# A change to a kernel

A Trainium2 kernel in Tile. Each change is traced through the code before it is run; then its result is given, and at the end why.

## The inputs

From the reference program:

~~~python
kernel_name = 'mk_sandwich_d1_jaxref_r2_a9e720'
_drawn_inputs = setup_inputs
def setup_inputs(seed: int=0):
    np.random.seed(seed)
    _w = jnp.asarray
    def _L0_attn_setup():
        import jax, jax.numpy as jnp
        import numpy as np
        H = 16
        W = 128
        NEG = -1000000000.0
        key = jax.random.key(seed)
        k1, k2 = jax.random.split(key)
        x = jax.random.normal(k1, (4, 2048, 512), dtype=jnp.float32)
        w_qkv = jax.random.normal(k2, (512, 1536), dtype=jnp.float32) * 0.02
        return {'x': x, 'w_qkv': w_qkv}
    _L0_attn_in = _L0_attn_setup()
    def _L0_ffn_setup():
        import jax, jax.numpy as jnp
        import numpy as np
        B, S, H, F, E = (8, 1024, 512, 2048, 8)
        INIT_LAMBDA = 0.2
        key = jax.random.key(seed)
        ks = jax.random.split(key, 12)
        std = 0.02
        return {'hidden_states': jax.random.normal(ks[0], (B, S, H), jnp.float32), 'gate_w1': jax.random.normal(ks[1], (H, H), jnp.float32) * 0.01, 'gate_b1': jnp.zeros((H,), jnp.float32), 'gate_w2': jax.random.normal(ks[2], (E, H), jnp.float32) * 0.01, 'gate_b2': jnp.full((E,), INIT_LAMBDA, jnp.float32), 'W1': jax.random.normal(ks[3], (F, H), jnp.float32) * std, 'b1': jax.random.normal(ks[4], (F,), jnp.float32) * std, 'W2': jax.random.normal(ks[5], (H, F), jnp.float32) * std, 'b2': jax.random.normal(ks[6], (H,), jnp.float32) * std, 'TW1': jax.random.normal(ks[7], (E, F, H), jnp.float32) * std, 'Tb1': jax.random.normal(ks[8], (E, F), jnp.float32) * std, 'TW2': jax.random.normal(ks[9], (E, H, F), jnp.float32) * std, 'Tb2': jax.random.normal(ks[10], (E, H), jnp.float32) * std}
    _L0_ffn_in = _L0_ffn_setup()
    _d = {'L0_attn_x': _L0_attn_in['x'], 'L0_attn_w_qkv': _L0_attn_in['w_qkv'], 'L0_ffn_gate_w1': _L0_ffn_in['gate_w1'], 'L0_ffn_gate_b1': _L0_ffn_in['gate_b1'], 'L0_ffn_gate_w2': _L0_ffn_in['gate_w2'], 'L0_ffn_gate_b2': _L0_ffn_in['gate_b2'], 'L0_ffn_W1': _L0_ffn_in['W1'], 'L0_ffn_b1': _L0_ffn_in['b1'], 'L0_ffn_W2': _L0_ffn_in['W2'], 'L0_ffn_b2': _L0_ffn_in['b2'], 'L0_ffn_TW1': _L0_ffn_in['TW1'], 'L0_ffn_Tb1': _L0_ffn_in['Tb1'], 'L0_ffn_TW2': _L0_ffn_in['TW2'], 'L0_ffn_Tb2': _L0_ffn_in['Tb2']}
    _x0 = _d['L0_attn_x']
    _d['L0_attn_x'] = jax.random.normal(jax.random.fold_in(jax.random.key(seed), 1), (4, 2048, 512), dtype=_x0.dtype)
    del _x0
    return _d
def setup_inputs(seed=0):
    import zlib
    import numpy as np
    out = dict(_drawn_inputs(seed))
    spreads = {'L0_ffn_gate_b1': (0.0, 0.737), 'L0_ffn_gate_b2': (0.20000000298023224, 0.2)}
    factors = {'L0_ffn_gate_w1': 3.548, 'L0_ffn_Tb1': 4.153, 'L0_ffn_Tb2': 2.72}
    for name, (base, spread) in spreads.items():
        noise = np.random.default_rng([zlib.crc32(name.encode()), seed]).standard_normal(out[name].shape)
        drawn = base * np.exp(spread * noise) if base else spread * noise
        out[name] = jnp.asarray(drawn.astype(out[name].dtype))
    for name, factor in factors.items():
        out[name] = (out[name] * factor).astype(out[name].dtype)
    return out
~~~

## The kernel

This version passes the check below. Parts that the changes do not touch are left out, as marked.

~~~python
from contextlib import ExitStack
import concourse.bass as bass
import concourse.tile as tile
from concourse import mybir
from concourse.bass import ts
from concourse.masks import make_identity
from concourse._compat import with_exitstack
F32 = mybir.dt.float32
AF = mybir.ActivationFunctionType
ALU = mybir.AluOpType
AX = mybir.AxisListType
PSUM = bass.MemoryType.PSUM
DRAM = bass.MemoryType.DRAM
P = 128
NB, L, D = 4, 2048, 512
H, E = 16, 32
W = 128
NW = L // W
KC = D // P
TB = 512
WB = TB // W
NBLK = L // TB
FF = 2048
NX = 8
FC = FF // P
HX = NX // 2
# ... lines 27 to 29 left out
def sandwich(ctx: ExitStack, tc: tile.TileContext, x, w_qkv, gw1, gb1, gw2, gb2, w1, b1, w2, b2, tw1, tb1, tw2, tb2, out):
    nc = tc.nc
    ctx.enter_context(tc.manual_schedule())
    const = ctx.enter_context(tc.tile_pool(name="const", bufs=1))
    small = ctx.enter_context(tc.tile_pool(name="small", bufs=4))
    mix = ctx.enter_context(tc.tile_pool(name="mix", bufs=2))
    wp = ctx.enter_context(tc.tile_pool(name="wp", bufs=1))
    dram = ctx.enter_context(tc.tile_pool(name="dram", bufs=1, space=DRAM))
    NBK = NB * NBLK
    NWA = NB * NW
    NS = NWA * KC
    HC = FC // 2
    Q = D // 2
    ident = const.tile([P, P], F32, name="ident")
    ones = const.tile([1, P], F32, name="ones")
    mhalf = const.tile([P, 1], F32, name="mhalf")
    g_all = [const.tile([P, NX], F32, name=f"g{b}") for b in range(NB)]
    mb1_all = [const.tile([P, FC], F32, name=f"mb1_{b}") for b in range(NB)]
    gw1_sb = const.tile([P, KC, D], F32, name="gw1_sb")
    gw2_sb = const.tile([P, KC, NX], F32, name="gw2_sb")
    gb1_sb = const.tile([P, KC], F32, name="gb1_sb")
    gb2_row = const.tile([P, NX], F32, name="gb2_row")
    gb2_col = const.tile([NX, 1], F32, name="gb2_col")
    b1_sb = const.tile([P, FC], F32, name="b1_sb")
    tb1_sb = const.tile([P, NX, FC], F32, name="tb1_sb")
    b2_sb = const.tile([1, D], F32, name="b2_sb")
    tb2_sb = const.tile([NX, D], F32, name="tb2_sb")
    x1_d = {W_: dram.tile([P, D], F32, name=f"x1d_{W_}") for W_ in range(NWA)}
    xT_d = {K: dram.tile([P, KC, TB], F32, name=f"xTd_{K}") for K in range(NBK)}
    m1_d = {
        (b, c, i): dram.tile([P, 2, n, Q], F32, name=f"m1d_{b}_{c}_{i}")
        for b in range(NB)
# ... lines 62 to 68 stand in the diff
        st = small.tile([P, 6], F32, tag="st", name=f"st_{tag}")
        nc.vector.bn_stats(st, src)
        mv = small.tile([P, 2], F32, tag="mv", name=f"mv_{tag}")
        nc.vector.bn_aggr(mv, st)
        ve = small.tile([P, 1], F32, tag="ve", name=f"ve_{tag}")
        nc.gpsimd.tensor_scalar(ve, mv[:, 1:2], EPS, None, ALU.add)
        rs = small.tile([P, 1], F32, tag="rs", name=f"rs_{tag}")
        nc.gpsimd.tensor_tensor(rs, ve, mhalf, ALU.pow)
        return mv, rs
# ... lines 78 to 153 stand in the diff
                    lhsT=gw2_sb[:, kc, :],
                    rhs=hm[:, kc : kc + 1],
                    start=(kc == 0),
                    stop=(kc == KC - 1),
# ... lines 158 to 176 stand in the diff
    win = {}
    oT_last = const.tile([P, KC, P], F32, name="oT_last")
    hsum_of = {
        b: const.tile([P, KC, NBLK], F32, name=f"hsum_{b}") for b in range(NB)
    }
    def out_transposes(W_, pt):
        for g in range(KC):
            nc.tensor.transpose(pt[:, g, :], win[W_]["oT"][:, g, :], ident)
    def out_scaled(W_, pt):
        st = win[W_]
        rden = small.tile([P, H], F32, tag="rden", name=f"rden_{W_}")
        nc.vector.reciprocal(rden, st["den"])
        a = st["a"]
        nc.vector.tensor_tensor(
            a.rearrange("p (h e) -> p h e", e=E),
            pt.rearrange("p g (r e) -> p (g r) e", e=E),
            rden.unsqueeze(2).to_broadcast([P, H, E]),
            ALU.mult,
        )
        st["sb"] = stats(a, f"b{W_}")
    def residual(W_):
        st = win[W_]
        x1 = st["x1"]
        normalize(x1, st["a"], st["sb"])
        nc.vector.tensor_tensor(x1, x1, st["x"], ALU.add)
        nc.sync.dma_start(x1_d[W_], x1)
        st["sc"] = stats(x1, f"c{W_}")
    def normed(W_):
        st = win[W_]
        normalize(st["xn2"], st["x1"], st["sc"])
    def xn2_transposes(W_, pt):
        for kc in range(KC):
            nc.tensor.transpose(pt[:, kc, :], win[W_]["xn2"][:, ts(kc, P)], ident)
    def xn2_store(W_, pt):
        K, w = divmod(W_, WB)
        xo = win[W_]["xo"]
        nc.scalar.copy(xo, pt)
        nc.sync.dma_start(xT_d[K][:, :, ts(w, P)], xo)
        del win[W_]
    xT_of, tT_of, w1_of = {}, {}, {}
    def load_block(K):
        xT_of[K] = wp.tile([P, KC, TB], F32, tag="w0", name=f"fxT_{K}")
        nc.sync.dma_start(xT_of[K], xT_d[K])
    def quarters(K):
        xT = xT_of[K]
        return [xT[:, 2 * i : 2 * i + 2, j * Q : (j + 1) * Q] for i in range(2) for j in range(2)]
    def right_sums(K):
        b11, b12, b21, b22 = quarters(K)
        t = tT_of[K] = wp.tile([P, 4, 2, Q], F32, tag="w1", name=f"tT_{K}")
        nc.vector.tensor_tensor(t[:, 0], b12, b11, ALU.subtract)
        nc.vector.tensor_tensor(t[:, 2], b22, b12, ALU.subtract)
        nc.vector.tensor_tensor(t[:, 1], b22, t[:, 0], ALU.subtract)
        nc.vector.tensor_tensor(t[:, 3], b21, t[:, 1], ALU.subtract)
# ... lines 230 to 235 stand in the diff
        ps_s = actx.enter_context(tc.tile_pool(name="ps_s", bufs=2, space=PSUM))
        ps_t = actx.enter_context(tc.tile_pool(name="ps_t", bufs=2, space=PSUM))
        ps_o = actx.enter_context(tc.tile_pool(name="ps_o", bufs=1, space=PSUM))
        ps_m = actx.enter_context(tc.tile_pool(name="ps_m", bufs=1, space=PSUM))
        def load_tile(K, t, tag, bufs):
            b, k = divmod(K, NBLK)
            xt = qkvp.tile([P, D], F32, tag=tag, bufs=bufs, name=f"{tag}_{K}_{t}")
            nc.sync.dma_start(xt, x[b, k * TB + t * P : k * TB + (t + 1) * P])
            return xt
        x_of, xs_of, xn_of, xnT_of, q_of, k_of, v_of, gT_of = {}, {}, {}, {}, {}, {}, {}, {}
        for t in range(WB):
            x_of[0, t] = load_tile(0, t, "x", 4)
        wqkv = [wp.tile([P, KC, D], F32, tag=f"w{i}", name=f"wqkv_{i}") for i in range(3)]
        for i in range(3):
            nc.sync.dma_start(wqkv[i], w_qkv[:, ts(i, D)].rearrange("(k p) o -> p k o", p=P))
        make_identity(nc, ident)
        nc.gpsimd.memset(ones, 1.0)
        nc.gpsimd.memset(mhalf, -0.5)
        def load_rest():
            nc.sync.dma_start(gw1_sb, gw1.rearrange("(k p) o -> p k o", p=P))
            nc.sync.dma_start(gw2_sb, gw2.rearrange("(k p) e -> p k e", p=P))
            nc.sync.dma_start(gb1_sb, gb1)
            nc.sync.dma_start(gb2_row, gb2.rearrange("e o -> o e").to_broadcast([P, NX]))
            nc.sync.dma_start(gb2_col, gb2)
            nc.sync.dma_start(b1_sb, b1)
            nc.sync.dma_start(tb1_sb, tb1)
            nc.sync.dma_start(b2_sb, b2)
            nc.sync.dma_start(tb2_sb, tb2)
        def norm_stats(K, t):
            xs_of[K, t] = stats(x_of[K, t], f"a{K}_{t}")
        def norm_tile(K, t):
            xn = work.tile([P, D], F32, tag="xn", name=f"xn_{K}_{t}")
            normalize(xn, x_of.pop((K, t)), xs_of.pop((K, t)))
            xn_of[K, t] = xn
        def place_tile(K, t, evac):
            if t == 0:
                xnT_of[K] = qkvp.tile([P, KC, TB], F32, tag="xnT", bufs=2, name=f"xnT_{K}")
            pt = ps_t.tile([P, KC, P], F32, tag="pt", name=f"pt_a{K}_{t}")
            xn = xn_of.pop((K, t))
            for kc in range(KC):
                nc.tensor.transpose(pt[:, kc, :], xn[:, ts(kc, P)], ident)
            evac(xnT_of[K][:, :, ts(t, P)], pt)
        def project(K, i, m, pm):
            if m == 0:
                d, name = (q_of, k_of, v_of)[i], "qkv"[i]
                d[K] = qkvp.tile([P, KC, TB], F32, tag=name, name=f"{name}_{K}")
            xnT = xnT_of[K]
            for kc in range(KC):
                if i < 2:
                    l, r = wqkv[i][:, kc, ts(m, P)], xnT[:, kc, :]
                else:
                    l, r = xnT[:, kc, ts(m, P)], wqkv[2][:, kc, :]
                nc.tensor.matmul(pm, lhsT=l, rhs=r, start=(kc == 0), stop=(kc == KC - 1))
        def projected(K, i, m, pm):
            if i == 0:
                nc.scalar.mul(q_of[K][:, m, :], pm, QSCALE)
            elif i == 1:
                nc.vector.tensor_copy(k_of[K][:, m, :], pm)
            else:
                nc.scalar.copy(v_of[K][:, m, :], pm)
        def span_of(W_):
            b, w = divmod(W_, NW)
            lo, hi = max(w - 1, 0), min(w + 1, NW - 1)
            return b * NW + lo, hi - lo + 1
        def open_window(W_):
            win[W_] = {
                "nm": small.tile([P, H], F32, tag="nm", name=f"nm_{W_}"),
                "den": small.tile([P, H], F32, tag="den", name=f"den_{W_}"),
                "pr": {},
                "prT": {},
            }
            if W_ == NWA - 1:
                win[W_]["oT"] = oT_last
                return
            win[W_] |= {
                "a": work.tile([P, D], F32, tag="a", name=f"a_{W_}"),
                "x1": work.tile([P, D], F32, tag="x1", name=f"x1_{W_}"),
                "xn2": work.tile([P, D], F32, tag="xn2", name=f"xn2_{W_}"),
                "oT": work.tile([P, KC, P], F32, tag="oT", name=f"oT_{W_}"),
                "xo": work.tile([P, KC, P], F32, tag="xo", name=f"xo_{W_}"),
                "x": load_tile(W_ // WB, W_ % WB, "xr", 3),
            }
        def scores(i):
            W_, g = divmod(i, KC)
# ... lines 320 to 322 left out
            st = win[W_]
            q = q_of[W_ // WB]
            runs = []
            for kb in sorted({j // WB for j in range(lo, lo + nk)}):
                js = [j for j in range(lo, lo + nk) if j // WB == kb]
                runs.append((kb, js[0] % WB, len(js), (js[0] - lo) * W))
            scs = [ps_s.tile([P, 2, TB], F32, tag="sc", name=f"sc_{i}_{u}") for u in range(2)]
            for r in range(4):
                rows = slice(r * E, (r + 1) * E)
                for kb, j0, nj, col in runs:
                    nc.tensor.matmul(
                        scs[r // 2][:, r % 2, col : col + nj * W],
                        lhsT=q[rows, g, ts(W_ % WB, W)],
                        rhs=k_of[kb][rows, g, j0 * W : (j0 + nj) * W],
# ... lines 337 to 339 left out
            for u in range(2):
                h = g * 4 + u * 2
                nc.vector.tensor_reduce(
                    st["nm"][:, h : h + 2], scs[u][:, :, : nk * W], AX.X, ALU.max, negate=True
                )
            st["sc", g] = scs
        def exponentials(i):
            W_, g = divmod(i, KC)
            nk = span_of(W_)[1]
            st = win[W_]
            scs = st.pop(("sc", g))
            for r in range(4):
                h = g * 4 + r
                pr = work.tile([P, 3 * W], F32, tag="pr", bufs=8, name=f"pr_{i}_{r}")
                nc.scalar.activation(
                    pr[:, : nk * W],
                    scs[r // 2][:, r % 2, : nk * W],
                    AF.Exp,
                    bias=st["nm"][:, h : h + 1],
                    accum_out=st["den"][:, h : h + 1],
                )
                st["pr"][h] = pr
        def turn(i, j):
            W_, g = divmod(i, KC)
            st = win[W_]
            pt = ps_t.tile([P, 4, W], F32, tag="pt", name=f"ptp_{i}_{j}")
# ... lines 366 to 375 stand in the diff
            lo, nk = span_of(W_)
            st = win[W_]
            if g == 0:
                st["po"] = ps_o.tile([P, KC, P], F32, tag="po", name=f"po_{W_}")
            for j in range(nk):
                kb, jj = divmod(lo + j, WB)
                prT = st["prT"].pop((g, j))
                for r in range(4):
                    h = g * 4 + r
                    nc.tensor.matmul(
                        st["po"][r * E : (r + 1) * E, g, :],
                        lhsT=v_of[kb][:, jj, h * E : (h + 1) * E],
                        rhs=prT[:, r, :],
                        start=(j == 0),
                        stop=(j == nk - 1),
                    )
            if g == KC - 1:
                nc.scalar.copy(st["oT"], st.pop("po"))
        slots = range(-16, NS + 64)
        dense = {i: None for i in slots}
        aux = {i: [] for i in slots}
        rest = {i: [] for i in slots}
        first = {i: [] for i in slots}
        for K in range(1, NBK):
            s0 = 4 * (4 * K - 5)
            if K > 1:
                for t in range(WB):
                    first[s0 + t - 6].append(lambda K=K, t=t: x_of.__setitem__((K, t), load_tile(K, t, "x", 4)))
                    rest[s0 + t - 3].append(lambda K=K, t=t: norm_stats(K, t))
                    rest[s0 + t - 2].append(lambda K=K, t=t: norm_tile(K, t))
                    aux[s0 + t].append(lambda K=K, t=t: place_tile(K, t, nc.vector.tensor_copy))
            for n, i in enumerate((0, 1, 2)):
                for m in range(KC):
                    dense[s0 + 4 + 4 * n + m] = (
# ... lines 410 to 429 stand in the diff
            fill(W_, pt)
            use(W_, pt)
        for W_ in range(NWA - 1):
            aux[4 * W_ + 4].append(lambda W_=W_: via_pt(out_transposes, out_scaled, W_, "pto"))
            rest[4 * W_ + 5].append(lambda W_=W_: residual(W_))
            rest[4 * W_ + 6].append(lambda W_=W_: normed(W_))
            aux[4 * W_ + 7].append(lambda W_=W_: via_pt(xn2_transposes, xn2_store, W_, "ptx"))
        first[240].append(lambda: load_first(0, 0, 0, wp, "w2"))
        first[240].append(lambda: load_block(0))
        rest[243].append(lambda: right_sums(0))
        for t in range(WB):
            norm_stats(0, t)
        for t in range(WB):
            norm_tile(0, t)
            place_tile(0, t, nc.scalar.copy)
        for t in range(WB):
            x_of[1, t] = load_tile(1, t, "x", 4)
        load_rest()
        for n, (i, m) in enumerate((i, m) for i in range(3) for m in range(KC)):
            if n % 2 == 0:
                pair = ps_s.tile([P, 2, TB], F32, tag="sc", name=f"pm0_{n}")
            project(0, i, m, pair[:, n % 2, :])
            projected(0, i, m, pair[:, n % 2, :])
            if n in (2, 3, 4, 5):
                norm_stats(1, n - 2)
            if n in (5, 6, 7, 8):
                norm_tile(1, n - 5)
            if n in (8, 9, 10, 11):
# ... lines 458 to 464 stand in the diff
            for f in first[i]:
                f()
            if i + 1 < NS:
                scores(i + 1)
            turn(i, 0)
            turn(i, 1)
            if i + 1 < NS:
                exponentials(i + 1)
            if dense[i]:
                pm = ps_m.tile([P, TB], F32, tag="pm", name=f"pm_{i}")
                dense[i][0](pm)
            if nk == 3:
                turn(i, 2)
            if dense[i]:
                dense[i][1](pm)
            for f in aux[i][:1]:
                f()
            values(i)
            for f in aux[i][1:]:
# ... lines 484 to 505 stand in the diff
        def left(n, which):
            i, j = divmod(which, 4)
            return w1_of[sets[n][1], i][:, :, j]
        def product(bank, factor, right, start):
            for f in range(2):
                for kc in range(2):
                    nc.tensor.matmul(
                        bank[:, f, :],
                        lhsT=factor[:, f, kc * P : (kc + 1) * P],
                        rhs=right[:, kc, :],
                        start=(start and f == 0 and kc == 0),
                        stop=True,
                        skip_group_check=True,
                    )
        def gelu(K, c, u, half, src):
            for f in range(2):
                nc.scalar.activation(
                    u[:, f, half * Q : (half + 1) * Q],
                    src[:, f, :],
                    AF.Gelu_apprx_tanh,
                    bias=mb1_all[K // NBLK][:, c + f : c + f + 1],
                )
        def begin(n):
            K, c = sets[n]
            b11, b12, b21, b22 = quarters(K)
            for cc in (c, c + HC):
                us[cc] = wts.tile([P, 2, TB], F32, tag=f"u{cc}", name=f"u{cc}_{K}")
            S = {
                "u": us[c],
                "u_": us[c + HC],
                "X": ps_x.tile([P, 2, Q], F32, tag="x", name=f"px_{n}"),
                "Z": ps_x.tile([P, 2, Q], F32, tag="z", name=f"pz_{n}"),
            }
            for name in "av":
                S[name] = io.tile([P, 2, Q], F32, tag="cp", bufs=5, name=f"cp{name}_{n}")
            product(S["X"], left(n, A11), b11, True)
            nc.scalar.copy(S["a"], S["X"])
            product(S["Z"], left(n, S1), tT_of[K][:, 0], True)
            nc.scalar.copy(S["v"], S["Z"])
            return S
        def middle(n, S, before, step):
            K, c = sets[n]
            b11, b12, b21, b22 = quarters(K)
            t, X, Z = tT_of[K], S["X"], S["Z"]
            Y = ps_y.tile([P, 2, Q], F32, tag="y", bufs=1, name=f"py_{n}")
            product(Y, left(n, A12), b21, True)
            step()
            nc.vector.tensor_tensor(S["a"], Y, S["a"], ALU.add)
            product(X, left(n, S2), t[:, 1], False)
            S["b"] = io.tile([P, 2, Q], F32, tag="cp", bufs=5, name=f"cpb_{n}")
            nc.scalar.copy(S["b"], X)
            if before:
                end(*before)
            gelu(K, c, S["u"], 0, S["a"])
            product(Z, left(n, S4), b22, False)
            step()
            nc.vector.tensor_tensor(S["b"], Z, S["b"], ALU.add)
            product(X, left(n, S3), t[:, 2], False)
            step()
            nc.vector.tensor_tensor(S["v"], X, S["v"], ALU.add)
            step()
        def end(n, S):
            K, c = sets[n]
            product(S["X"], left(n, A22), tT_of[K][:, 3], False)
# ... lines 570 to 679 stand in the diff
    L0_attn_w_qkv,
    L0_ffn_gate_w1,
    L0_ffn_gate_b1,
    L0_ffn_gate_w2,
    L0_ffn_gate_b2,
    L0_ffn_W1,
    L0_ffn_b1,
    L0_ffn_W2,
    L0_ffn_b2,
    L0_ffn_TW1,
    L0_ffn_Tb1,
    L0_ffn_TW2,
    L0_ffn_Tb2,
):
    import numpy as np
    import concourse.bacc as bacc
    from concourse.bass_utils import run_bass_kernel_spmd
    a = np.asarray
    laid = {
        "x": a(L0_attn_x),
        "w_qkv": a(L0_attn_w_qkv),
        "gw1": a(L0_ffn_gate_w1).T,
        "gb1": a(L0_ffn_gate_b1).reshape(KC, P).T,
        "gw2": a(L0_ffn_gate_w2).T,
        "gb2": a(L0_ffn_gate_b2).reshape(NX, 1),
        "w1": a(L0_ffn_W1).reshape(FC, P, KC, P).transpose(0, 3, 2, 1).reshape(FC, P, D),
        "b1": a(L0_ffn_b1).reshape(FC, P).T,
        "w2": a(L0_ffn_W2).T.reshape(FC, P, D),
        "b2": a(L0_ffn_b2).reshape(1, D),
        "tw1": a(L0_ffn_TW1).reshape(NX, FC, P, KC, P).transpose(0, 1, 4, 3, 2).reshape(NX, FC, P, D),
        "tb1": a(L0_ffn_Tb1).reshape(NX, FC, P).transpose(2, 0, 1),
        "tw2": a(L0_ffn_TW2).transpose(0, 2, 1).reshape(NX, FC, P, D),
# ... lines 712 to 715 left out
    for name in _INS:
        arr = np.ascontiguousarray(laid[name])
        arrays[f"in_{name}"] = arr
        args.append(nc.dram_tensor(f"in_{name}", arr.shape, mybir.dt.from_np(arr.dtype), kind="ExternalInput").ap())
    args.append(nc.dram_tensor("out_0", (NB, L, D), F32, kind="ExternalOutput").ap())
# ... lines 721 to 724 left out
~~~

## The check

Each version is built for the chip and then run in the instruction-level simulator with its race detector on. The run must end, and the outputs must be finite and agree with the reference within bounds. A version can fail by a data race, a semaphore race, a deadlock, NaN or inf, wrong values, a read of memory that it has not written, or a refusal by the build. The simulator fills memory that was never written with NaN and refuses most reads of bytes that still belong to an earlier tile. Tile gives a tile its slot at its first write; tiles of one tag take their slots in the order in which the code first writes them, while other ready work may be reordered; a deadlock over slots is found when the kernel is built. The race detector takes semaphore waits and drains, with what follows from them, as order. Queue order serves between TensorE's matmuls and transposes, except in the row-tile case below; on another engine it does not order a compute instruction's write after an earlier compute instruction's read, whatever the distance. It also counts as data races, when nothing orders them, two engines on one PSUM bank and 32-partition quadrant, reads included; two matmuls from different row tiles of one tiling mode into one bank and quadrant; and two Pool instructions in which different Q7 cores both read or both write the same 16 partitions, the cores being counted from each operand's start partition. A wait on an engine's compute instruction covers its earlier compute instructions. Most reads of SBUF or PSUM bytes last written under another tensor's name are refused, padding included.

## Change 1, to the kernel above

~~~diff
--- before.py
+++ after.py
@@ -62,7 +62,7 @@
         for c in range(0, HC, 2)
         for i, n in enumerate((4, 3))
     }
-    m2_d = {(b, c): dram.tile([P, 2, D], F32, name=f"m2d_{b}_{c}") for b in range(NB) for c in range(HC)}
+    m2_d = {b: dram.tile([P, 7, HC, Q], F32, name=f"m2d_{b}") for b in range(NB)}
     mb2_d = {b: dram.tile([P, D], F32, name=f"mb2d_{b}") for b in range(NB)}
     A11, A12, S1, S2, S4, S3, A22 = range(7)
     def stats(src, tag):
@@ -78,76 +78,80 @@
     def normalize(dst, src, sm):
         mv, rs = sm
         nc.vector.tensor_scalar(dst, src, mv[:, 0:1], rs, ALU.subtract, ALU.mult)
-    def mixer(b):
-        todo = [(s, c, e) for s in range(2) for c in range(HC) for e in range(NX)]
+    def mixer():
+        todo = [(b, s, c, e) for b in range(NB) for s in range(2) for c in range(HC) for e in range(NX)]
         ets, accs = {}, {}
         late = []
         def halves(t):
             return t.rearrange("(h c) p d -> c p h d", h=2)
         def load(n):
-            s, c, e = todo[n]
+            b, s, c, e = todo[n]
             base, exps = ((w1, tw1), (w2, tw2))[s]
             if e == 0:
                 acc = mix.tile([P, 2, D], F32, tag="acc", name=f"acc_{b}_{s}_{c}")
                 nc.sync.dma_start(acc, halves(base)[c])
-                accs[s, c] = acc
+                accs[b, s, c] = acc
             et = mix.tile([P, 2, D], F32, tag="exps", bufs=4, name=f"exps_{b}_{s}_{c}_{e}")
             nc.sync.dma_start(et, halves(exps[e])[c])
             ets[n] = et
-        def store_first(c, acc, sums):
-            early, later = (m1_d[b, c - c % 2, i][:, c % 2] for i in range(2))
-            nc.sync.dma_start(early[:, A11 : A12 + 1, :], acc[:, 0, :].rearrange("p (q d) -> p q d", d=Q))
-            nc.sync.dma_start(early[:, S1 : S2 + 1, :], sums[:, 0:2, :])
-            nc.sync.dma_start(later[:, S4 - 4, :], sums[:, 2, :])
-            nc.sync.dma_start(later[:, S3 - 4 : A22 - 3, :], acc[:, 1, :].rearrange("p (q d) -> p q d", d=Q))
+        def store(b, s, c, acc, sums):
+            rows = acc.rearrange("p h (q d) -> p h q d", d=Q)
+            if s == 0:
+                early, later = (m1_d[b, c - c % 2, i][:, c % 2] for i in range(2))
+                nc.sync.dma_start(early[:, A11 : A12 + 1, :], rows[:, 0])
+                nc.sync.dma_start(early[:, S1 : S2 + 1, :], sums[:, 0:2, :])
+                nc.sync.dma_start(later[:, S4 - 4, :], sums[:, 2, :])
+                nc.sync.dma_start(later[:, S3 - 4 : A22 - 3, :], rows[:, 1])
+            else:
+                nc.sync.dma_start(m2_d[b][:, A11 : A12 + 1, c, :], rows[:, :, 0, :])
+                nc.sync.dma_start(m2_d[b][:, S1 : S4 + 1, c, :], sums)
+                nc.sync.dma_start(m2_d[b][:, S3 : A22 + 1, c, :], rows[:, :, 1, :])
         for n in range(3):
             load(n)
-        for n, (s, c, e) in enumerate(todo):
+        for n, (b, s, c, e) in enumerate(todo):
             if n + 3 < len(todo):
                 load(n + 3)
             for f in late:
                 f()
             late = []
-            acc = accs[s, c]
+            acc = accs[b, s, c]
             nc.vector.scalar_tensor_tensor(acc, ets.pop(n), g_all[b][:, e : e + 1], acc, ALU.mult, ALU.add)
+            yield
             if e == NX - 1:
-                del accs[s, c]
-                if s == 0:
-                    yield
-                    a11, a12, a21, a22 = (acc[:, i, j * Q : (j + 1) * Q] for i in range(2) for j in range(2))
-                    sums = mix.tile([P, 3, Q], F32, tag="sums", bufs=1, name=f"sums_{b}_{c}")
-                    nc.vector.tensor_tensor(sums[:, 0, :], a21, a22, ALU.add)
-                    nc.vector.tensor_tensor(a21, a11, a21, ALU.subtract)
-                    nc.vector.tensor_tensor(sums[:, 1, :], sums[:, 0, :], a11, ALU.subtract)
-                    nc.vector.tensor_tensor(sums[:, 2, :], a12, sums[:, 1, :], ALU.subtract)
-                    late.append(lambda c=c, acc=acc, sums=sums: store_first(c, acc, sums))
-                else:
-                    late.append(lambda c=c, acc=acc: nc.sync.dma_start(m2_d[b, c], acc))
-            yield
+                del accs[b, s, c]
+                q = [[acc[:, h, j * Q : (j + 1) * Q] for j in range(2)] for h in range(2)]
+                a11, a12, a21, a22 = (q[i][j] if s == 0 else q[j][i] for i in range(2) for j in range(2))
+                sums = mix.tile([P, 3, Q], F32, tag="sums", bufs=1, name=f"sums_{b}_{s}_{c}")
+                nc.vector.tensor_tensor(sums[:, 0, :], a21, a22, ALU.add)
+                nc.vector.tensor_tensor(a21, a11, a21, ALU.subtract)
+                nc.vector.tensor_tensor(sums[:, 1, :], sums[:, 0, :], a11, ALU.subtract)
+                nc.vector.tensor_tensor(sums[:, 2, :], a12, sums[:, 1, :], ALU.subtract)
+                late.append(lambda b=b, s=s, c=c, acc=acc, sums=sums: store(b, s, c, acc, sums))
+                yield
         for f in late:
             f()
     def gate_matmuls(pm, xT, oc):
         for kc in range(KC):
             nc.tensor.matmul(pm, lhsT=gw1_sb[:, kc, ts(oc, P)], rhs=xT[:, kc, :], start=(kc == 0), stop=(kc == KC - 1))
-    def gate_sum(pm, K, oc, hsum, pool):
-        hr = pool.tile([P, TB], F32, tag="r", name=f"hr_{K}_{oc}")
+    def gate_sum(pm, K, oc, hsum, spare):
+        hr = spare(f"hr_{K}_{oc}")
         k = K % NBLK
         nc.scalar.activation(hr, pm, AF.Relu, bias=gb1_sb[:, oc : oc + 1], accum_out=hsum[:, oc, k : k + 1])
-    def gate_end(b, hsum, pool, ps, tag):
+    def gate_end(b, hsum, spare, bank):
         hm = small.tile([P, KC], F32, tag="hm", name=f"hm_{b}")
         gc = small.tile([NX, 1], F32, tag="gc", name=f"gc_{b}")
-        hbs, gcbs = [], []
+        hbs = []
+        gcb = small.tile([NX, P], F32, tag="gcb", bufs=1, name=f"gcb_{b}")
         def means():
             nc.vector.tensor_reduce(hm, hsum, AX.X, ALU.add)
             nc.vector.tensor_scalar(hm, hm, 1.0 / L, None, ALU.mult)
+            hb = spare(f"hb_{b}").rearrange("p (k t) -> p k t", t=P)
+            nc.vector.tensor_copy(hb, hm.unsqueeze(2).to_broadcast([P, KC, P]))
+            hbs.append(hb)
+        def experts():
+            pg = bank(f"pg_{b}")
             for kc in range(KC):
-                hb = pool.tile([P, P], F32, tag="hb", bufs=4, name=f"hb_{b}_{kc}")
-                nc.vector.tensor_copy(hb, hm[:, kc : kc + 1].to_broadcast([P, P]))
-                hbs.append(hb)
-        def experts():
-            pg = ps.tile([P, D], F32, tag=tag, bufs=3 if tag == "py" else 1, name=f"pg_{b}")
-            for kc in range(KC):
-                nc.tensor.matmul(pg[:, :NX], lhsT=hbs[kc], rhs=gw2_sb[:, kc, :], start=(kc == 0), stop=(kc == KC - 1))
+                nc.tensor.matmul(pg[:, :NX], lhsT=hbs[0][:, kc, :], rhs=gw2_sb[:, kc, :], start=(kc == 0), stop=(kc == KC - 1))
             for kc in range(KC):
                 nc.tensor.matmul(
                     pg[:NX, NX : NX + 1],
@@ -158,19 +162,17 @@
                 )
             nc.vector.tensor_tensor(g_all[b], pg[:, :NX], gb2_row, ALU.add)
             nc.vector.tensor_tensor(gc, pg[:NX, NX : NX + 1], gb2_col, ALU.add)
-            gcb = pool.tile([NX, P], F32, tag="gcb", bufs=1, name=f"gcb_{b}")
             nc.vector.tensor_copy(gcb, gc.to_broadcast([NX, P]))
-            gcbs.append(gcb)
             mb1 = mb1_all[b]
             for e in range(NX):
                 nc.vector.scalar_tensor_tensor(
                     mb1, tb1_sb[:, e, :], g_all[b][:, e : e + 1], b1_sb if e == 0 else mb1, ALU.mult, ALU.add
                 )
         def biases():
-            pb = ps.tile([P, D], F32, tag=tag, bufs=3 if tag == "py" else 1, name=f"pb_{b}")
-            nc.tensor.matmul(pb, lhsT=gcbs[0], rhs=tb2_sb, start=True, stop=False)
+            pb = bank(f"pb_{b}")
+            nc.tensor.matmul(pb, lhsT=gcb, rhs=tb2_sb, start=True, stop=False)
             nc.tensor.matmul(pb, lhsT=ones, rhs=b2_sb, start=False, stop=True)
-            mb2 = pool.tile([P, D], F32, tag="r", name=f"mb2s_{b}")
+            mb2 = spare(f"mb2s_{b}")
             nc.scalar.copy(mb2, pb)
             nc.sync.dma_start(mb2_d[b], mb2)
         return means, experts, biases
@@ -230,6 +232,7 @@
     def load_first(b, c, i, pool, tag):
         w1_of[c, i] = pool.tile([P, 2, (4, 3)[i], Q], F32, tag=tag, name=f"w1_{c}_{i}_{b}")
         nc.sync.dma_start(w1_of[c, i], m1_d[b, c, i])
+    blend = mixer()
     with ExitStack() as actx:
         qkvp = actx.enter_context(tc.tile_pool(name="qkvp", bufs=2))
         work = actx.enter_context(tc.tile_pool(name="work", bufs=2))
@@ -366,10 +369,7 @@
             for r in range(4):
                 nc.tensor.transpose(pt[:, r, :], st["pr"][g * 4 + r][:, ts(j, W)], ident)
             prT = work.tile([P, 4, W], F32, tag="prT", bufs=4, name=f"prT_{i}_{j}")
-            if j == 0:
-                nc.vector.tensor_copy(prT, pt)
-            else:
-                nc.scalar.copy(prT, pt)
+            nc.scalar.copy(prT, pt)
             st["prT"][g, j] = prT
         def values(i):
             W_, g = divmod(i, KC)
@@ -410,20 +410,24 @@
                         lambda pm, K=K, i=i, m=m: project(K, i, m, pm),
                         lambda pm, K=K, i=i, m=m: projected(K, i, m, pm),
                     )
+        def spare(name):
+            return work.tile([P, TB], F32, tag="hr", name=name)
+        def spare_bank(name):
+            return ps_m.tile([P, TB], F32, tag="pm", name=name)
         def load_gate(K):
             gT_of[K] = qkvp.tile([P, KC, TB], F32, tag="xnT", bufs=2, name=f"gT_{K}")
             nc.sync.dma_start(gT_of[K], xT_d[K])
-        gate_at = {K: 4 * (4 * (K + 3) - 5) for K in range(11)} | {11: 236, 12: 240, 13: 244, 14: 248}
+        gate_at = {K: 4 * (4 * (K + 3) - 5) for K in range(11)} | {11: 204, 12: 220, 13: 236, 14: 248}
         for K, s0 in gate_at.items():
             first[s0 - 2].append(lambda K=K: load_gate(K))
             for oc in range(KC):
                 dense[s0 + oc] = (
                     lambda pm, K=K, oc=oc: gate_matmuls(pm, gT_of[K], oc),
-                    lambda pm, K=K, oc=oc: gate_sum(pm, K, oc, hsum_of[K // NBLK], work),
+                    lambda pm, K=K, oc=oc: gate_sum(pm, K, oc, hsum_of[K // NBLK], spare),
                 )
             if K % NBLK == NBLK - 1:
                 b = K // NBLK
-                for j, f in enumerate(gate_end(b, hsum_of[b], work, ps_m, "pm")):
+                for j, f in enumerate(gate_end(b, hsum_of[b], spare, spare_bank)):
                     rest[s0 + KC + j].append(f)
         def via_pt(fill, use, W_, tag):
             pt = ps_t.tile([P, KC, P], F32, tag="pt", name=f"{tag}_{W_}")
@@ -458,7 +462,6 @@
                 place_tile(1, n - 8, nc.vector.tensor_copy)
         scores(0)
         exponentials(0)
-        blend = mixer(0)
         for i in range(NS):
             W_, g = divmod(i, KC)
             nk = span_of(W_)[1]
@@ -484,22 +487,15 @@
                 f()
             for f in rest[i]:
                 f()
-            if i >= 84 and i % 6 != 5:
-                next(blend, None)
-        for _ in blend:
-            pass
+            if i >= 84:
+                for _ in range(1 if i % 3 == 2 else 2):
+                    next(blend)
     with ExitStack() as fctx:
         wts = fctx.enter_context(tc.tile_pool(name="wts", bufs=1, reuse_waits="tile"))
         io = fctx.enter_context(tc.tile_pool(name="io", bufs=2, reuse_waits="tile"))
         ps_x = fctx.enter_context(tc.tile_pool(name="ps_x", bufs=2, space=PSUM, reuse_waits="tile"))
         ps_y = fctx.enter_context(tc.tile_pool(name="ps_y", bufs=1, space=PSUM, reuse_waits="tile"))
-        x1s, us, w2_of, mb2_of = {}, {}, {}, {}
-        def load_second(b):
-            mb2_of[b] = io.tile([P, D], F32, tag="mb2", bufs=1, name=f"mb2_{b}")
-            nc.sync.dma_start(mb2_of[b], mb2_d[b])
-            for c in range(HC):
-                w2_of[b, c] = wts.tile([P, 2, D], F32, tag=f"w2_{c}", name=f"w2_{c}_{b}")
-                nc.sync.dma_start(w2_of[b, c], m2_d[b, c])
+        x1s, us, t1s, w2s, mb2_of = {}, {}, {}, {}, {}
         sets = [(K, c) for K in range(NBK) for c in range(0, HC, 2)]
         def home(c, i):
             return (wp, "w2") if c == i == 0 else (wts, f"w1_{c}_{i}")
@@ -570,110 +566,176 @@
             gelu(K, c, S["u"], 1, S["b"])
             gelu(K, c + HC, S["u_"], 1, S["v"])
             gelu(K, c + HC, S["u_"], 0, S["X"])
+            b12, b22 = S["u"][:, :, Q:], S["u_"][:, :, Q:]
+            t1s[c] = wts.tile([P, 2, Q], F32, tag=f"t1_{c}", name=f"t1_{c}_{K}")
+            nc.gpsimd.tensor_tensor(t1s[c], b12, S["u"][:, :, :Q], ALU.subtract)
+            nc.gpsimd.tensor_tensor(b12, b22, b12, ALU.subtract)
             b, k = divmod(K, NBLK)
             if k == NBLK - 1 and b + 1 < NB:
                 for i in range(2):
                     load_first(b + 1, c, i, *home(c, i))
-        def output(K, t, closing, between):
-            b = K // NBLK
-            n = f"{K}_{t}"
-            py = ps_y.tile([P, D], F32, tag="py", bufs=3, name=f"pyo_{n}")
-            order = [c for c in range(FC) if c % HC < HC - 2] + [c for c in range(FC) if c % HC >= HC - 2]
-            for i, c in enumerate(order):
-                if i == 4 and closing:
+        order = [A11, S1, A12, S2, S4, S3, A22]
+        def load_second(g):
+            K, j = divmod(g, 7)
+            if K < NBK:
+                w2s[g] = wts.tile([P, HC, Q], F32, tag="w2s", bufs=3, name=f"w2s_{g}")
+                nc.sync.dma_start(w2s[g], m2_d[K // NBLK][:, order[j]])
+        def product2(K, j, bank, right, start, closing=None):
+            w = w2s.pop(7 * K + j)
+            for c in range(HC):
+                if c == 2 and closing:
                     end(*closing)
-                nc.tensor.matmul(
-                    py,
-                    lhsT=us[c - c % 2][:, c % 2, ts(t, P)],
-                    rhs=w2_of[b, c % HC][:, c // HC, :],
-                    start=(i == 0),
-                    stop=(i == FC - 1),
-                )
-            between()
-            y = io.tile([P, D], F32, tag="y", name=f"y_{n}")
-            nc.vector.tensor_tensor(y, py, mb2_of[b], ALU.add)
-            return y, stats(y, f"d{n}")
-        def finish(K, t, ysm):
-            y, sm = ysm
+                for t in range(2):
+                    nc.tensor.matmul(
+                        bank[:, t, :],
+                        lhsT=right(c - c % 2)[:, c % 2, ts(t, P)],
+                        rhs=w[:, c, :],
+                        start=(start and c == t == 0),
+                        stop=True,
+                        skip_group_check=True,
+                    )
+            load_second(7 * K + j + 3)
+        def bank2(tag, name):
+            return ps_y.tile([P, 2, Q], F32, tag=tag, name=name)
+        def second(K, closing, steps, load_x1):
+            mb = mb2_of[K // NBLK]
+            mlo, mhi = (mb[:, i * Q : (i + 1) * Q].unsqueeze(1).to_broadcast([P, 2, Q]) for i in range(2))
+            y = {h: io.tile([P, 2, D], F32, tag=f"y{h}", bufs=1, name=f"y{h}_{K}") for h in range(2)}
+            (c11, c21), (c12, c22) = ((y[h][:, :, :Q], y[h][:, :, Q:]) for h in range(2))
+            add = lambda out, bank, other: nc.vector.tensor_tensor(out, bank, other, ALU.add)
+            b11 = lambda c: us[c][:, :, :Q]
+            t3 = lambda c: us[c][:, :, Q:]
+            b21 = lambda c: us[c + HC][:, :, :Q]
+            b22 = lambda c: us[c + HC][:, :, Q:]
+            t1 = lambda c: t1s[c]
+            X, Z, Y = bank2("x2", f"px2_{K}"), bank2("z2", f"pz2_{K}"), bank2("y2", f"py2_{K}")
+            product2(K, 0, X, b11, True, closing)
+            steps()
+            add(c11, X, mlo)
+            yield
+            product2(K, 1, Z, t1, True)
+            steps()
+            add(c22, Z, mhi)
+            yield
+            product2(K, 2, Y, b21, True)
+            for c in range(0, HC, 2):
+                nc.gpsimd.tensor_tensor(t1s[c], b22(c), t1s[c], ALU.subtract)
+            steps()
+            add(c11, Y, c11)
+            yield
+            product2(K, 3, X, t1, False)
+            for c in range(0, HC, 2):
+                nc.gpsimd.tensor_tensor(b21(c), b21(c), t1s[c], ALU.subtract)
+            steps()
+            add(c12, X, mlo)
+            yield
+            product2(K, 4, Z, b22, False)
+            steps()
+            add(c12, Z, c12)
+            load_x1(K, 2)
+            load_x1(K, 3)
+            yield
+            product2(K, 5, X, t3, False)
+            steps()
+            add(c21, X, mhi)
+            add(c22, X, c22)
+            yield
+            Y = bank2("y2", f"py2b_{K}")
+            product2(K, 6, Y, b21, True)
+            sm = [stats(y[1][:, t, :], f"d{K}_{t + 2}") for t in range(2)]
+            steps()
+            add(c21, Y, c21)
+            for t in range(2):
+                finish(K, t + 2, y[1][:, t, :], sm[t])
+            for t in range(2):
+                pending.append((K, t, y[0][:, t, :], stats(y[0][:, t, :], f"d{K}_{t}")))
+                load_x1(K, t)
+            yield
+        def load_x1(K, t):
+            x1s[K, t] = io.tile([P, D], F32, tag="x1", name=f"fx1_{K}_{t}")
+            nc.sync.dma_start(x1s[K, t], x1_d[K * WB + t])
+        def finish(K, t, y, sm):
             b, k = divmod(K, NBLK)
-            r = io.tile([P, D], F32, tag="r", name=f"r_{K}_{t}")
-            normalize(r, y, sm)
-            nc.vector.tensor_tensor(r, r, x1s.pop((K, t)), ALU.add)
-            return lambda: nc.sync.dma_start(out[b, k * TB + t * P : k * TB + (t + 1) * P], r)
+            x1 = x1s.pop((K, t))
+            normalize(y, y, sm)
+            nc.vector.tensor_tensor(x1, x1, y, ALU.add)
+            nc.sync.dma_start(out[b, k * TB + t * P : k * TB + (t + 1) * P], x1)
         last = NWA - 1
         gT_last = []
+        places = [io.tile([P, 2, D], F32, tag=f"y{h}", bufs=1, name=f"last_{h}") for h in range(2)]
         win[last] |= {
-            n: io.tile([P, D], F32, tag=tag, name=f"{n}_last")
-            for n, tag in (("a", "y"), ("x", "x1"), ("x1", "x1"), ("xn2", "r"))
+            "a": places[0][:, 0, :],
+            "xo": places[0][:, 1, :].rearrange("p (k t) -> p k t", t=P),
+            "x1": places[1][:, 0, :],
+            "xn2": places[1][:, 1, :],
+            "x": io.tile([P, D], F32, tag="x1", name="x_last"),
         }
-        win[last]["xo"] = io.tile([P, D], F32, tag="y", name="xo_last").rearrange("p (k t) -> p k t", t=P)
-        def in_py(fill, use):
-            pt = ps_y.tile([P, KC, P], F32, tag="py", bufs=3, name=f"pl_{use.__name__}")
+        def in_bank(fill, use):
+            pt = bank2("x2", f"pl_{use.__name__}").rearrange("p a (b t) -> p (a b) t", t=P)
             fill(last, pt)
             use(last, pt)
+        def spare(name):
+            return io.tile([P, 2, Q], F32, tag="cp", bufs=5, name=name).rearrange("p a b -> p (a b)")
+        def spare_bank(name):
+            return ps_x.tile([P, 2, Q], F32, tag="x", name=name).rearrange("p a b -> p (a b)")
         def load_gate_last():
             gT_last.append(wp.tile([P, KC, TB], F32, tag="w0", name="gT_last"))
             nc.sync.dma_start(gT_last[0], xT_d[NBK - 1])
         def gate_last(oc):
-            pm = ps_y.tile([P, TB], F32, tag="py", bufs=3, name=f"pmg_last_{oc}")
+            pm = ps_x.tile([P, 2, Q], F32, tag="xz"[oc % 2], name=f"pmg_last_{oc}").rearrange("p a b -> p (a b)")
             gate_matmuls(pm, gT_last[0], oc)
-            gate_sum(pm, NBK - 1, oc, hsum_of[NB - 1], io)
-        last_end = gate_end(NB - 1, hsum_of[NB - 1], io, ps_y, "py")
+            gate_sum(pm, NBK - 1, oc, hsum_of[NB - 1], spare)
+        last_end = gate_end(NB - 1, hsum_of[NB - 1], spare, spare_bank)
         hooks = {
-            ("set", 0): [lambda: in_py(out_transposes, out_scaled)],
+            ("set", 0): [lambda: in_bank(out_transposes, out_scaled)],
             ("set", 1): [lambda: residual(last)],
             ("set", 2): [lambda: normed(last)],
-            ("set", 3): [lambda: in_py(xn2_transposes, xn2_store)],
-            ("out", 0, 0): [lambda: gate_last(0), lambda: gate_last(1), lambda: gate_last(2), lambda: gate_last(3)],
-            ("out", 0, 1): [last_end[0]],
-            ("out", 0, 2): [last_end[1]],
-            ("out", 0, 3): [last_end[2]],
+            ("set", 3): [lambda: in_bank(xn2_transposes, xn2_store)],
+            ("product", 0, 0): [load_gate_last],
+            ("product", 0, 2): [lambda: gate_last(0), lambda: gate_last(1), lambda: gate_last(2), lambda: gate_last(3)],
+            ("product", 0, 4): [last_end[0]],
+            ("product", 0, 5): [last_end[1]],
+            ("product", 0, 6): [last_end[2]],
         }
         for c in range(0, HC, 2):
             for i in range(2):
                 if c or i:
                     load_first(0, c, i, *home(c, i))
         nc.sync.dma_start(win[last]["x"], x[NB - 1, L - P :])
-        load_second(0)
-        pending, blend = None, iter(())
+        for g in range(3):
+            load_second(g)
+        pending = []
+        def step():
+            next(blend, None)
+        def steps():
+            for _ in range(2):
+                next(blend, None)
+        def nothing():
+            pass
         for K in range(NBK):
             b, k = divmod(K, NBLK)
+            if k == 0:
+                mb2_of[b] = io.tile([P, D], F32, tag="mb2", bufs=1, name=f"mb2_{b}")
+                nc.sync.dma_start(mb2_of[b], mb2_d[b])
             before = None
             for c in range(0, HC, 2):
                 n = K * (HC // 2) + c // 2
                 S = begin(n)
+                middle(n, S, before, step if K else nothing)
+                before = (n, S)
                 if pending:
-                    finish(*pending)()
-                    pending = None
-                middle(n, S, before, lambda: next(blend, None))
-                before = (n, S)
+                    finish(*pending.pop(0))
                 for f in hooks.get(("set", n), ()):
                     f()
-            if k == 0 and b + 1 < NB:
-                blend = mixer(b + 1)
-            for t in range(WB):
-                if t == 1 and K + 1 < NBK:
+            for j, _ in enumerate(second(K, before, steps, load_x1)):
+                if j == 3 and K + 1 < NBK:
                     load_block(K + 1)
-                x1s[K, t] = io.tile([P, D], F32, tag="x1", name=f"fx1_{K}_{t}")
-                nc.sync.dma_start(x1s[K, t], x1_d[K * WB + t])
-                def between():
-                    store = finish(*pending) if pending else None
-                    for j in range(6 if b == 0 else 5):
-                        next(blend, None)
-                        if j == 1 and store:
-                            store()
-                pending = K, t, output(K, t, before if t == 0 else None, between)
-                if t == 0 and K == 0:
-                    load_gate_last()
-                if t == 2 and K + 1 < NBK:
+                if j == 5 and K + 1 < NBK:
                     right_sums(K + 1)
-                for f in hooks.get(("out", K, t), ()):
+                for f in hooks.get(("product", K, j), ()):
                     f()
-            if k == NBLK - 1 and b + 1 < NB:
-                for _ in blend:
-                    pass
-                load_second(b + 1)
-        finish(*pending)()
+        for p in pending:
+            finish(*p)
 _INS = ["x", "w_qkv", "gw1", "gb1", "gw2", "gb2", "w1", "b1", "w2", "b2", "tw1", "tb1", "tw2", "tb2"]
 def kernel(
     L0_attn_x,
~~~

### Trace

**Step 1, the hunks in order.**
- `m2_d`: 4 DRAM tiles `[P, 7, HC, Q]` replace 32 of `[P, 2, D]`.
- `mixer()`: one generator over all four batches; the second layer also gets `sums`; `store` writes m1_d or m2_d.
- `gate_sum`/`gate_end`: scratch comes from `spare`/`bank`; `hb` is one `[P, 4, 128]` tile; `gcb` moves to `small`, bufs=1.
- `blend = mixer()` is created before attention.
- `turn`: every prT copy is on ScalarE.
- `gate_at`: K=11..14 at 204, 220, 236, 248; tag "hr" in `work`.
- Attention loop: 2, 2, 1 `next(blend)` from i=84; the draining loop goes.
- `end`: new `t1_{c}` tiles and two Pool subtracts.
- `second`/`product2`: seven-product second layer; tags w2s (3), x2, z2, y2, y0, y1.
- `hooks` and the main loop are rearranged.

**Step 2, generator counts.** Each batch has 2·8·8 = 128 plain yields plus 16 extra, 144; all four give 576. Slots 84..255 are 172: 57 triples of 5, plus 2 for i=255 (255%3=0), gives 287. `next(blend)` has no default there, but 287 < 576, so no StopIteration.

Is g_all written before its read? g_all[0]: gate K=3 has s0=76, experts in rest[81], and the first `next` is at 84. g_all[1] is first read at next 145: 140 are spent by i=167, two at 168, two at 169, so 145 falls at i=170; K=7 has s0=140, experts in rest[145]. g_all[2] is first read at 289, in block 0; its experts run at rest[209]. Block 0 spends 14 (`nothing` in `middle`), reaching 301; later blocks spend 16+14=30. g_all[3] is needed at 433: 421 after K=4, so inside K=5, while experts run at product (0,5).

**Step 3, are the mixed weights stored before they load?** Batch 1's last sums come at next 288 and its late store at 289, both in block 0. m2_d[1] is first read by g=28, issued from K=3, j=4. Batch 2 ends at 433 (K=5) and is read from K=7. Batch 3 ends at 577, in K=10 (571 after K=9), and is read from K=11. Batch 0 is finished by i=170; `load_first(0, 0, 0...)` is at 240 and `load_second(0)` after attention.

**Step 4, mix slots.** acc has bufs=2: the next acc load is issued at e=5, and the acc two groups back was stored at e=0 of this group. exps has bufs=4: load n+3 reuses tile n-1, already consumed. sums has bufs=1: rewritten at the group's end, stored at the next e=0. None needs a later instruction to free it.

**Step 5, layout and algebra.** For s=1, a_ij = q[j][i]: i the D half, j the FF half. a12 = acc[:,1,:Q], and `rows[:, :, 0, :]` is (a11, a12) into slots 0,1. `sums` goes to 2,3,4. `rows[:, :, 1, :]` is (a21, overwritten by a11-a21 = S3, and a22) into 5,6. Shapes are `[P,2,Q]`, `[P,3,Q]`, `[P,2,Q]`, matching.

Products: X=A11·B11, c11=X+mlo; Z=S1·T1, c22=Z+mhi; Y=A12·B21 finishes c11; X+=S2·T2, c12=X+mlo; Z+=S4·B22, c12+=Z; X+=S3·T3, c21=X+mhi, c22+=X; Y=A22·(B21-T2), c21+=Y. That is the Winograd form, with the lo bias on the D-lo quarters and each bias once. y[0] holds tokens 0..255, y[1] 256..511, so t+2 for y[1] is right.

**Step 6, does an in-place T overwrite something needed later?** In `end`, t1 = b12-b11 precedes `b12 = b22-b12` (T3), and original b12 has no later reader. t1s becomes T2 after product 1 used T1; b21 is rewritten after product 2 used the original and after T2 exists. Product 6 takes the new one. In product 0, `closing` runs at c=2, so us[6], us[14] and t1s[6] exist before c=6. The Pool operands are SBUF fp32 from partition 0, so each core keeps its own 16 partitions; the in-place operand has the identical pattern. Orders between Pool, PE and ACT are plain tile dependencies, which Tile tracks.

**Step 7, PSUM.** ps_x: x, z at 2 each, 4 banks; ps_y: y, x2, z2, y2, 4 banks; total 8. `start=(start and c == t == 0)` clears the bank once, and t=1 finds clear bits and overwrites. The Trainium skill's PSUM page gives exactly this idiom for two groups with disjoint columns. j=3,4,5 accumulate with start False on bits set by j=0 and j=1. The second y2 tile is written after the first's read at j=2. `in_bank` uses x2 in sets 0 and 3, before px2_0. `gate_last`, pg and pb take x/z only when no S is open (all ended in product 0).

**Step 8, FFN slots.** w2s: `load_second(g+3)` follows the matmuls that popped g. y0: last readers are the pending finishes, in sets 0 and 1 of the next block; next write is its j=0. y1: last read in `finish` at j=6, next write at j=1. The x1 ring of 2: (K,2),(K,3) load at j=4 and finish at j=6 before (K,0),(K,1) load; those finish before the next j=4. Stats tags have 4, at most 2 held. w0: fxT_0's last reader is `middle` of set 3; gT_last loads after product 0 and is read after product 2; `load_block(1)` is at j=3. w1: tT's last reader is `closing`; rewritten at j=5. cp: five live at most during sets; hr, hb and mb2 use it between sets.

**Step 9, attention slots.** gT_11 loads at first[202]; window 47 stores at 195. K=12: 218 against 211; K=13: 234 against 227; K=14: 246 against 243. Dense slots: projections of K=14 use 208..219 and of K=15 224..235; gates use 204..207, 220..223, 236..239, 248..251: disjoint. The xnT ring: xnT_14 at 204 needs xnT_13, done at 203; xnT_15 at 220 needs xnT_14, done at 219. "pm" in rest follows that slot's dense use. The redefined `spare` is a later binding; the attention lambdas have run by then.

**Step 10, space and legality.** wts: w2 8×4 KiB becomes w2s 3×8 plus t1 4×2, 32 KiB both. io: drops from about 26.5 to 24 KiB; `small` gains 0.5. Each DVE add has one PSUM input. places: last_0/last_1 are used only in sets 0..3, and each read part is written first.

**Step 11, forecast.** No fault was found. The riskiest new access is the in-place Pool rewrite of us and t1s between products, closed by the program order of `product2(K, 2, ...)`, the subtracts and `product2(K, 3, ...)` under tracked dependencies. What `reuse_waits="tile"` does exactly is not shown. The version should pass.

Verdict before the run: it passes the check (chance of passing: 87 in 100).

### Result

The version passed the check. It also gave the right result on a Trainium2 chip.

## Why change 1 passed

A near version deadlocked:

~~~text
DeadlockException: Deadlock detected!
Tile cpb_5_20429 (needed by I-20430, InstTensorCopy from kernel.py::552) is waiting for a slot of tag 'cp' of pool 'io' (bufs=5); all of that tag's slots are held by cpa_5_20402, cpb_4_20366, cpv_4_20342, cpv_5_20403, hb_3_20396.
Tile exps_2_0_2_5_20466 (needed by I-20467, InstDMACopy from kernel.py::95) is waiting for a slot of tag 'exps' of pool 'mix' (bufs=4); all of that tag's slots are held by exps_2_0_2_1_20384, exps_2_0_2_2_20388, exps_2_0_2_3_20450, exps_2_0_2_4_20462.
If the tiles on a line above must be live at the same time, raise bufs= for their tag or give some of them another tag.
  line 783, in kernel: with tile.TileContext(nc) as tc:
~~~

From that version to this one:

~~~diff
--- before.py
+++ after.py
@@ -678,5 +678,5 @@
             return io.tile([P, 2, Q], F32, tag="cp", bufs=5, name=name).rearrange("p a b -> p (a b)")
         def spare_bank(name):
-            return bank2("x2", name).rearrange("p a b -> p (a b)")
+            return ps_x.tile([P, 2, Q], F32, tag="x", name=name).rearrange("p a b -> p (a b)")
         def load_gate_last():
             gT_last.append(wp.tile([P, KC, TB], F32, tag="w0", name="gT_last"))
@@ -694,7 +694,7 @@
             ("product", 0, 0): [load_gate_last],
             ("product", 0, 2): [lambda: gate_last(0), lambda: gate_last(1), lambda: gate_last(2), lambda: gate_last(3)],
-            ("set", 4): [last_end[0]],
-            ("set", 5): [last_end[1]],
-            ("set", 6): [last_end[2]],
+            ("product", 0, 4): [last_end[0]],
+            ("product", 0, 5): [last_end[1]],
+            ("product", 0, 6): [last_end[2]],
         }
         for c in range(0, HC, 2):
~~~

The place most easily broken is the five-slot ring `cp` in `io`, which `spare` borrows for the last gate's `hr`, `hb` and `mb2s` tiles. Through two neighbouring sets it is full: the previous set's `b` and `v`, and this set's `a`, `v` and `b`. `end(*before)`, whose `gelu` calls read the previous `b` and `v` last, is written after `nc.scalar.copy(S["b"], X)`.

The near version ran `last_end[0]` at `("set", 4)` and `last_end[1]` at `("set", 5)`. So `hb_3` was written after `middle(4)` and last read after `middle(5)`. Inside `middle(5)` the slots were held by `cpa_5`, `cpb_4`, `cpv_4`, `cpv_5` and `hb_3`, exactly the message's list. `cpb_5` waited, while `end(4)` and the `experts` that would free slots stood behind it in code order. The waiting `exps` tile is likely a consequence.

This version uses `("product", 0, 4)`, `("product", 0, 5)` and `("product", 0, 6)`. `closing` has already run `end(3)` in product 0, and `begin(4)` comes after the hook of product 6, so `hb` has no set tile beside it. The deciding rules, that a slot is free only after its tile's last access and that `tc.manual_schedule()` holds each engine to the written order, fit the message: all five tiles that it lists as holding slots still had a reader to come. The `spare_bank` move from `x2` to `x` is not what the message concerns; that edit alone was not run.

The trace in hindsight. The forecast was right. Step 8 decided it, by "five live at most during sets; hr, hb and mb2 use it between sets": that is the very ring on which the near version deadlocked. It did not spell out that the ring is full, with no slot to spare, while `middle` writes its `b`. Step 11 chose the in-place Pool subtracts as the riskiest access, a real one that the pass also covers. Step 11's open doubt about `reuse_waits="tile"` stays open: the pass shows only that it did no harm in this build, its simulator run and the run on the chip. No step leaned on left-out lines.

To carry over. When a hook borrows a slot of a ring that a software pipeline fills, count the live tiles from the borrowed tile's first write to its last reader, and check that no pipeline tile written in between needs the slot it holds.
